# Attention phase, GpSimd: ordering of the waits ahead of the DMAs that load the row-shift parts into the query stacks, with a small engine instruction added there

A Trainium2 kernel in raw Bass, reviewed for correctness before it was run.

## The reference

~~~python
import numpy as np
import jax
import jax.numpy as jnp
def _softmax(x, axis=-1):
    return jax.nn.softmax(x, axis=axis)
def _gelu(x):
    return jax.nn.gelu(x, approximate=True)
def _silu(x):
    return jax.nn.silu(x)
def _sigmoid(x):
    return jax.nn.sigmoid(x)
def _layernorm(x, axis=-1, eps=1e-05):
    m = jnp.mean(x, axis=axis, keepdims=True)
    v = jnp.var(x, axis=axis, keepdims=True)
    return (x - m) / jnp.sqrt(v + eps)
def _scatter_add(tgt, idx, src, axis=0):
    return tgt.at[idx].add(src)
def _segment_sum(src, seg, n):
    return jax.ops.segment_sum(src, seg, n)
kernel_name = 'mk_xattn_ffn_d2_seqx_r4_acfe2b'
def setup_inputs(seed: int=0):
    np.random.seed(seed)
    _w = jnp.asarray
    def _rec_inputs():
        import jax
        import jax.numpy as jnp
        _rk = jax.random.key(seed)
        x = 0.5 + 0.2887 * jax.random.normal(jax.random.fold_in(_rk, 1), (4, 512, 512), jnp.float32)
        _lenS = 512 - jax.random.randint(jax.random.fold_in(_rk, 7), (4,), 0, max(1, 512 // 4) + 1, jnp.int32)
        _lenS2 = 512 - jax.random.randint(jax.random.fold_in(_rk, 8), (4,), 0, max(1, 512 // 4) + 1, jnp.int32)
        _ctx_512P = jax.random.normal(jax.random.fold_in(_rk, 11), (4, 16, 128), jnp.float32)
        _ctx_512c = jax.random.dirichlet(jax.random.fold_in(_rk, 511), 0.3 * jnp.ones((16,), jnp.float32), (4, 512))
        _ctx_512t = jnp.einsum('bsk,bkd->bsd', _ctx_512c, _ctx_512P)
        _ctx_512t = _ctx_512t * jax.lax.rsqrt(jnp.mean(jnp.square(_ctx_512t)) + 1e-12) * 0.953939
        ctx_512 = -0.000392918 + 0.999932 * (_ctx_512t + 0.3 * jax.random.normal(jax.random.fold_in(_rk, 611), (4, 512, 128), jnp.float32))
        return (x, ctx_512)
    x, ctx_512 = _rec_inputs()
    def _L0_xattn_setup():
        import jax, jax.numpy as jnp
        import numpy as np
        B, N, D = (16, 512, 128)
        H = 4
        TOP_K_RATIO = 0.3
        key = jax.random.key(seed)
        k1, k2, k3, k4 = jax.random.split(key, 4)
        h = jax.random.normal(k1, (B, N, D), dtype=jnp.float32)
        adj_raw = jax.random.uniform(k2, (B, N, N), dtype=jnp.float32)
        lim = 1.0 / np.sqrt(D)
        Wq = jax.random.uniform(k3, (D, D), minval=-lim, maxval=lim, dtype=jnp.float32)
        Wk = jax.random.uniform(k4, (D, D), minval=-lim, maxval=lim, dtype=jnp.float32)
        gamma_raw = jnp.float32(-0.85)
        return {'h': h, 'adj_raw': adj_raw, 'Wq': Wq, 'Wk': Wk, 'gamma_raw': gamma_raw}
    _L0_xattn_all = _L0_xattn_setup()
    _L0_xattn_in = {k: v for k, v in _L0_xattn_all.items() if k in ('Wq', 'Wk', 'gamma_raw')}
    del _L0_xattn_all
    def _L0_ffn_setup():
        import jax, jax.numpy as jnp
        import numpy as np
        ACT_BITS = 8
        EPS = 1e-05
        def act_quant(x, bits=ACT_BITS):
            qb = float(2 ** (bits - 1))
            scale = qb / jnp.clip(jnp.max(jnp.abs(x), axis=-1, keepdims=True), EPS)
            xq = jnp.clip(jnp.round(x * scale), -qb, qb - 1) / scale
            return x + jax.lax.stop_gradient(xq - x)
        def weight_quant(w):
            scale = 1.0 / jnp.clip(jnp.mean(jnp.abs(w)), EPS)
            wq = jnp.clip(jnp.round(w * scale), -1.0, 1.0) / scale
            return w + jax.lax.stop_gradient(wq - w)
        def fwht(x):
            shape = x.shape
            n = shape[-1]
            x = x.reshape(-1, n)
            h = 1
            while h < n:
                x = x.reshape(-1, n // (2 * h), 2, h)
                a, b = (x[..., 0, :], x[..., 1, :])
                x = jnp.stack([a + b, a - b], axis=-2).reshape(-1, n)
                h *= 2
            return (x * (1.0 / np.sqrt(n)).astype(np.float32)).reshape(shape)
        def bitlinear(x, w):
            return jnp.einsum('bsh,oh->bso', act_quant(x), weight_quant(w))
        def h_bitlinear(x, w):
            return jnp.einsum('bsh,oh->bso', act_quant(fwht(x)), weight_quant(w))
        key = jax.random.key(seed)
        k1, k2, k3, k4 = jax.random.split(key, 4)
        H, I = (512, 2048)
        B, S = (4, 512)
        std_in = 1.0 / np.sqrt(H)
        std_mid = 1.0 / np.sqrt(I)
        return {'x': jax.random.normal(k1, (B, S, H), dtype=jnp.float32), 'w_gate': jax.random.normal(k2, (I, H), dtype=jnp.float32) * std_in, 'w_up': jax.random.normal(k3, (I, H), dtype=jnp.float32) * std_in, 'w_down': jax.random.normal(k4, (H, I), dtype=jnp.float32) * std_mid}
    _L0_ffn_all = _L0_ffn_setup()
    _L0_ffn_in = {k: v for k, v in _L0_ffn_all.items() if k in ('w_gate', 'w_up', 'w_down')}
    del _L0_ffn_all
    def _L1_xattn_setup():
        import jax, jax.numpy as jnp
        import numpy as np
        B, S, E = (2, 512, 512)
        QH, KVH = (32, 8)
        D = E // QH
        G = QH // KVH
        DROPOUT = 1.0
        key = jax.random.key(seed)
        k1, k2, k3 = jax.random.split(key, 3)
        q = jax.random.normal(k1, (B, S, E), dtype=jnp.float32)
        k = jax.random.normal(k2, (B, S, E // G), dtype=jnp.float32)
        v = jax.random.normal(k3, (B, S, E // G), dtype=jnp.float32)
        return {'q': q, 'k': k, 'v': v}
    _L1_xattn_all = _L1_xattn_setup()
    _L1_xattn_in = {k: v for k, v in _L1_xattn_all.items() if k in ()}
    del _L1_xattn_all
    def _L1_ffn_setup():
        import jax, jax.numpy as jnp
        import numpy as np
        E4M3_MAX = 448.0
        def _quant_e4m3(t):
            amax = jnp.max(jnp.abs(t)).astype(jnp.float32)
            scale = jnp.maximum(amax / E4M3_MAX, 1e-12)
            fp8 = (t.astype(jnp.float32) / scale).astype(jnp.float8_e4m3fn)
            return (fp8, scale)
        def _scaled_mm(a_fp8, b_fp8, sa, sb):
            acc = jnp.matmul(a_fp8.astype(jnp.float32), b_fp8.astype(jnp.float32))
            return (acc * (sa * sb)).astype(jnp.bfloat16)
        key = jax.random.key(seed)
        k1, k2 = jax.random.split(key)
        x = jax.random.normal(k1, (4, 512, 512), dtype=jnp.bfloat16)
        weight = (jax.random.normal(k2, (512, 512), dtype=jnp.bfloat16) * 0.02).astype(jnp.bfloat16)
        return {'x': x, 'weight': weight}
    _L1_ffn_all = _L1_ffn_setup()
    _L1_ffn_in = {k: v for k, v in _L1_ffn_all.items() if k in ('weight',)}
    del _L1_ffn_all
    return {'x': x, 'ctx_512': ctx_512, 'L0_xattn_Wq': _L0_xattn_in['Wq'], 'L0_xattn_Wk': _L0_xattn_in['Wk'], 'L0_xattn_gamma_raw': _L0_xattn_in['gamma_raw'], 'L0_ffn_w_gate': _L0_ffn_in['w_gate'], 'L0_ffn_w_up': _L0_ffn_in['w_up'], 'L0_ffn_w_down': _L0_ffn_in['w_down'], 'L1_ffn_weight': _L1_ffn_in['weight']}
def reference(x, ctx_512, L0_xattn_Wq, L0_xattn_Wk, L0_xattn_gamma_raw, L0_ffn_w_gate, L0_ffn_w_up, L0_ffn_w_down, L1_ffn_weight):
    import jax
    import jax.numpy as jnp
    def _L0_xattn_ref(h, adj_raw, Wq, Wk, gamma_raw):
        import jax, jax.numpy as jnp
        import numpy as np
        B, N, D = (16, 512, 128)
        H = 4
        TOP_K_RATIO = 0.3
        b, n, dm = h.shape
        d = dm // H
        Q = (h @ Wq.T).reshape(b, n, H, d).transpose(0, 2, 1, 3)
        K = (h @ Wk.T).reshape(b, n, H, d).transpose(0, 2, 1, 3)
        sim = jnp.einsum('bhnd,bhmd->bnm', Q, K) / (jnp.sqrt(jnp.float32(d)) * H)
        k = max(1, int(n * TOP_K_RATIO))
        topk_vals = jax.lax.top_k(sim, k)[0]
        threshold = topk_vals[:, :, -1:]
        sparse_mask = (sim >= threshold).astype(sim.dtype)
        A_learned = jax.nn.sigmoid(sim) * sparse_mask
        A_learned = (A_learned + jnp.swapaxes(A_learned, -1, -2)) * 0.5
        gamma = jax.nn.sigmoid(gamma_raw)
        return (1.0 - gamma) * adj_raw + gamma * A_learned
    def _L0_ffn_ref(x, w_gate, w_up, w_down):
        import jax, jax.numpy as jnp
        import numpy as np
        ACT_BITS = 8
        EPS = 1e-05
        def act_quant(x, bits=ACT_BITS):
            qb = float(2 ** (bits - 1))
            scale = qb / jnp.clip(jnp.max(jnp.abs(x), axis=-1, keepdims=True), EPS)
            xq = jnp.clip(jnp.round(x * scale), -qb, qb - 1) / scale
            return x + jax.lax.stop_gradient(xq - x)
        def weight_quant(w):
            scale = 1.0 / jnp.clip(jnp.mean(jnp.abs(w)), EPS)
            wq = jnp.clip(jnp.round(w * scale), -1.0, 1.0) / scale
            return w + jax.lax.stop_gradient(wq - w)
        def fwht(x):
            shape = x.shape
            n = shape[-1]
            x = x.reshape(-1, n)
            h = 1
            while h < n:
                x = x.reshape(-1, n // (2 * h), 2, h)
                a, b = (x[..., 0, :], x[..., 1, :])
                x = jnp.stack([a + b, a - b], axis=-2).reshape(-1, n)
                h *= 2
            return (x * (1.0 / np.sqrt(n)).astype(np.float32)).reshape(shape)
        def bitlinear(x, w):
            return jnp.einsum('bsh,oh->bso', act_quant(x), weight_quant(w))
        def h_bitlinear(x, w):
            return jnp.einsum('bsh,oh->bso', act_quant(fwht(x)), weight_quant(w))
        gate = bitlinear(x, w_gate)
        up = bitlinear(x, w_up)
        intermediate = jax.nn.silu(gate) * up
        return h_bitlinear(intermediate, w_down)
    def _L1_xattn_ref(q, k, v):
        import jax, jax.numpy as jnp
        import numpy as np
        B, S, E = (2, 512, 512)
        QH, KVH = (32, 8)
        D = E // QH
        G = QH // KVH
        DROPOUT = 1.0
        b, s, _ = q.shape
        qh = q.reshape(b, s, KVH, G, D).transpose(0, 2, 3, 1, 4)
        kh = k.reshape(b, s, KVH, D).transpose(0, 2, 1, 3)
        vh = v.reshape(b, s, KVH, D).transpose(0, 2, 1, 3)
        scale = 1.0 / jnp.sqrt(jnp.float32(D))
        scores = jnp.einsum('bkgsd,bktd->bkgst', qh, kh) * scale
        attn = jax.nn.softmax(scores, axis=-1) / DROPOUT
        out = jnp.einsum('bkgst,bktd->bkgsd', attn, vh)
        return out.transpose(0, 3, 1, 2, 4).reshape(b, s, E)
    def _L1_ffn_ref(x, weight):
        import jax, jax.numpy as jnp
        import numpy as np
        E4M3_MAX = 448.0
        def _quant_e4m3(t):
            amax = jnp.max(jnp.abs(t)).astype(jnp.float32)
            scale = jnp.maximum(amax / E4M3_MAX, 1e-12)
            fp8 = (t.astype(jnp.float32) / scale).astype(jnp.float8_e4m3fn)
            return (fp8, scale)
        def _scaled_mm(a_fp8, b_fp8, sa, sb):
            acc = jnp.matmul(a_fp8.astype(jnp.float32), b_fp8.astype(jnp.float32))
            return (acc * (sa * sb)).astype(jnp.bfloat16)
        w_fp8, w_scale = _quant_e4m3(weight)
        x2d = x.reshape(-1, x.shape[-1])
        x_fp8, x_scale = _quant_e4m3(x2d)
        out2d = _scaled_mm(x_fp8, w_fp8.T, x_scale, w_scale)
        return out2d.reshape(*x.shape[:-1], out2d.shape[-1])
    x = x + _L0_xattn_ref(ctx_512, _layernorm(x, axis=-1), L0_xattn_Wq, L0_xattn_Wk, L0_xattn_gamma_raw)
    x = x + _L0_ffn_ref(_layernorm(x, axis=-1), L0_ffn_w_gate, L0_ffn_w_up, L0_ffn_w_down)
    x = x + _L1_xattn_ref(_layernorm(x, axis=-1), ctx_512, ctx_512)
    x = x + _L1_ffn_ref(_layernorm(x, axis=-1), L1_ffn_weight)
    return x
_drawn_inputs = setup_inputs
def setup_inputs(seed=0):
    import zlib
    import numpy as np
    out = dict(_drawn_inputs(seed))
    spreads = {}
    factors = {}
    for name, (base, spread) in spreads.items():
        noise = np.random.default_rng([zlib.crc32(name.encode()), seed]).standard_normal(out[name].shape)
        drawn = base * np.exp(spread * noise) if base else spread * noise
        out[name] = jnp.asarray(drawn.astype(out[name].dtype))
    for name, factor in factors.items():
        out[name] = (out[name] * factor).astype(out[name].dtype)
    return out
~~~

## The kernel before

This version passed the check below.

Parts that the change does not touch are left out, as marked.

~~~python
from contextlib import ExitStack
import numpy as np
import concourse.bass as bass
import concourse.mybir as mybir
from concourse.alu_op_type import AluOpType as ALU
ACT = mybir.ActivationFunctionType
AX = mybir.AxisListType
F32, F16, BF16, I32 = mybir.dt.float32, mybir.dt.float16, mybir.dt.bfloat16, mybir.dt.int32
P = 128
B, S, D = 4, 512, 512
C = 128
I = 2048
NT = B * S // P
TB = S // P
KT = D // P
IT = I // P
KV, HD = 8, 16
G = 4
HEADS = KV * G
TOPK = int(S * 0.3)
TARGET = TOPK - 4.0
COUNTS = 6
EPS = 1e-5
R32 = 1.5 * 2.0 ** 23
QB = 128.0
SIM_SCALE = 1.0 / (np.sqrt(32.0) * 4)
PAIRS = ((0, 0), (0, 1), (1, 0), (0, 2), (2, 0), (1, 1))
KROWS = HD * len(PAIRS)
ROWS = KROWS + 3
VW = 32
# ... lines 31 to 49 left out
def program(nc, x, ctx_in, wq, wk, gamma, w_gate, w_up, w_down, w_out, eye, had, out):
    with ExitStack() as stack:
        total = 53200
        mem = stack.enter_context(nc.sbuf_tensor("mem", [P, total], F32))
        ps = stack.enter_context(nc.psum_tensor("ps", [P, 8, 512], F32))
        a = Arena(mem)
        m = dict(
            X=a.take([NT, D]),
            CTX=a.take([NT, C]),
            EYE=a.take([P]), HAD=a.take([P]), ONES=a.take([P]),
            EYEB=a.take([P], BF16),
            WGT=a.take([KT, I], BF16), WUT=a.take([KT, I], BF16), WDT=a.take([IT, D], BF16),
            WOT=a.take([KT, D], BF16),
            GAM=a.take([4]),
            WM=a.take([4]),
            XM=a.take([NT]), XQS=a.take([NT]), GS=a.take([NT]), US=a.take([NT]),
            NHALF=a.take([NT]),
            KP=a.take([3, NT * P], BF16),
            AMAX=a.take([NT]),
# ... lines 69 to 71 left out
        m["QD"] = nc.dram_tensor("q_parts", (3, D, NT * P), BF16).ap()
        m["KD"] = nc.dram_tensor("k_parts", (3, C, NT * P), BF16).ap()
# ... lines 74 to 85 left out
def prepare(nc, stack, mem, base, ps, m, x, ctx_in, wq, wk, gamma, w_gate, w_up, w_down, w_out, eye, had):
    sem = lambda n: stack.enter_context(nc.semaphore(n))
    a = Arena(mem, base)
    raw = [a.take([IT * D]) for _ in range(3)]
    WO = Arena(mem, base + 3 * IT * D).take([KT, D], BF16)
    a = Arena(mem, base)
    SIM = a.take([NT, S])
    CT, QT, KTT = a.take([NT * P]), a.take([NT * P]), a.take([NT * P])
    WQ, WK, WQT, WKT = a.take([P]), a.take([P]), a.take([P]), a.take([P])
    TH = a.take([2, S])
    CMP = a.take([NT, S], BF16)
    KR = a.take([2, S])
    XH = a.take([S])
# ... lines 99 to 105 left out
    BEST, PICK, IOTA = (a.take([NT, 9]) for _ in range(3))
    assert a.at <= base + 3 * IT * D
    a = Arena(mem, base + 3 * IT * D + words([KT, D], BF16))
    PART = a.take([3, 4])
    WSUM = a.take([4])
    WS = a.take([4])
    AM = a.take([2])
# ... lines 113 to 116 left out
    with nc.Block() as block:
# ... lines 118 to 137 left out
        NG = I * D // P // P // 8
# ... lines 139 to 162 left out
        def _(pe):
# ... lines 164 to 167 left out
            for n in range(3):
                pe.wait_ge(tern, n + 1)
                T = terns[n]
# ... lines 171 to 492 left out
def ffn(nc, stack, mem, base, ps, m):
    sem = lambda n: stack.enter_context(nc.semaphore(n))
    a = Arena(mem, base)
    XS = a.take([2, D])
    XQ = a.take([D])
    GC = a.take([2])
    QP = a.take([2, 3, KT, 2 * P], BF16)
    XQT = a.take([2, KT, P], BF16)
    SG = a.take([2, 512])
    H0, H1 = a.take([2, IT, P]), a.take([IT, P])
    ZT = a.take([2, 4, P])
    YC, HQ = a.take([4, 512]), a.take([4, 512])
    HQT = a.take([IT, P], BF16)
    XN = a.take([D])
    XR = XN
    st, mv = a.take([6]), a.take([2])
    var, rstd, t0, t1 = (a.take([1]) for _ in range(4))
    YM = a.take([4])
# ... lines 511 to 521 left out
    FS = 56
# ... lines 523 to 530 left out
    with nc.Block() as block:
# ... lines 532 to 634 left out
                        ins.then_inc(y_ps, 1)
                    if has[4] and c == 1:
                        pe.wait_ge(n_ok, i - 3)
                        if has[0]:
                            pe.wait_ge(xt_ok, i + 1)
                        elif after(i, 5):
                            pe.wait_ge(q_ok, i - 4)
                        for k in range(KT):
                            ins = pe.transpose(TC[:, k * P:(k + 1) * P], XN[:, k * P:(k + 1) * P], m["EYE"])
                        ins.then_inc(n_ps, 1)
            steps(pe, step)
        def level(eng, lev, slot, lo, hi):
            h = 8 >> lev
            bufs = (H0[:, slot, :, lo:hi], H1[:, :, lo:hi])
            s4, d4 = (x.rearrange("p (n two h) f -> p n two h f", two=2, h=h) for x in (bufs[lev % 2], bufs[1 - lev % 2]))
            eng.tensor_tensor(d4[:, :, 0], s4[:, :, 0], s4[:, :, 1], ALU.add)
            eng.tensor_tensor(d4[:, :, 1], s4[:, :, 0], s4[:, :, 1], ALU.subtract)
            return eng.drain()
        @block.gpsimd
        def _(pool):
            def step(i, t, b, has):
                if has[1]:
                    pool.wait_ge(in_ok, 4 * i)
                    level(pool, 0, (t - 1) % 2, FS, P)
                if has[4]:
                    pool.wait_ge(var_ok, i - 3)
                    pool.tensor_tensor(rstd, var, m["NHALF"][:, 0:1], ALU.pow).then_inc(rs_ok, 1)
                if has[1]:
                    for lev in (1, 2, 3):
                        ins = level(pool, lev, (t - 1) % 2, FS, P)
                    ins.then_inc(hp_ok, 1)
            steps(pool, step)
        @block.vector
        def _(v):
            def step(i, t, b, has):
                if has[0]:
                    if after(i, 2):
                        v.wait_ge(sg_ok, 4 * (i - 1))
                    v.tensor_scalar(XS[:, t % 2, :], tile(m["X"], i), column(m["XM"], i), column(m["XQS"], i),
                                    ALU.subtract, ALU.mult)
                    v.tensor_copy(GC[:, t % 2:t % 2 + 1], column(m["GS"], i))
                    v.drain().then_inc(xs_ok, 1)
                if has[1]:
                    v.drain()
                    level(v, 0, (t - 1) % 2, 0, FS)
                if has[4]:
                    X = tile(m["X"], i - 4)
                    v.wait_ge(d_ps, i - 3)
                    v.scalar_tensor_tensor(out=X, in0=Dn, scalar=C2[:, t % 2:t % 2 + 1], in1=X, op0=ALU.mult, op1=ALU.add).then_inc(x_ok, 1)
                    v.drain()
                    v.bn_stats(st, X)
                    v.drain()
                    v.bn_aggr(mv, st)
                    v.drain()
                    if after(i, 5):
                        v.wait_ge(rs_ok, i - 4)
                    v.tensor_scalar(var, mv[:, 1:2], EPS, None, ALU.add).then_inc(var_ok, 1)
                if has[0]:
                    v.wait_ge(xt_ps, i + 1)
                    if after(i, 2):
                        v.wait_ge(u_ps, 4 * (i - 1))
                    v.tensor_scalar(XQT[:, t % 2, :, :], TC.rearrange("p (a b) -> p a b", a=KT),
                                    -R32, QB - 1, ALU.add, ALU.min).then_inc(xt_ok, 1)
                for c in range(4):
                    if has[1] and c:
                        ins = level(v, c, (t - 1) % 2, 0, FS)
                        if c == 3:
                            ins.then_inc(hv_ok, 1)
                    if has[0]:
                        v.wait_ge(sg_ok, 4 * i + c + 1)
                        v.wait_ge(u_ps, 4 * i + c + 1)
                        if has[2]:
                            v.wait_ge(zt_ps, 4 * (i - 2) + c + 1)
                        v.tensor_tensor(H0[:, t % 2, 4 * c:4 * c + 4, :], SG[:, c % 2, :].rearrange("p (a b) -> p a b", a=4),
                                        Up.rearrange("p (a b) -> p a b", a=4), ALU.mult).then_inc(in_ok, 1)
                    if has[4] and c == 0:
                        v.wait_ge(rs_ok, i - 3)
                        if after(i, 5):
                            v.wait_ge(n_ps, i - 4)
                        v.tensor_scalar(XN, X, mv[:, 0:1], rstd[:, 0:1], ALU.subtract, ALU.mult).then_inc(n_ok, 1)
                    if has[3]:
                        v.wait_ge(ht_ps, 4 * (i - 3) + c + 1)
                        if c == 0 and has[4]:
                            v.wait_ge(d_ps, i - 3)
                        v.tensor_scalar(HQT[:, 4 * c:4 * c + 4, :], TA.rearrange("p (a b) -> p a b", a=4),
                                        -R32, QB - 1, ALU.add, ALU.min).then_inc(ht_ok, 1)
                    if has[2]:
                        v.wait_ge(yc_ok, 4 * (i - 2) + c + 1)
                        v.tensor_reduce(YM[:, c:c + 1], YC[:, c, :], AX.X, ALU.max, apply_absolute_value=True)
                    if has[4] and c == 2:
                        slot, cols = t // 2, slice(t % 2 * P, (t % 2 + 1) * P)
                        T = TC.rearrange("p (a b) -> p a b", a=KT)
                        R = XR.rearrange("p (a b) -> p a b", a=KT)
                        v.wait_ge(q0_ok, i - 3)
                        v.tensor_tensor(R, T, QP[:, slot, 0, :, cols], ALU.subtract)
                        v.drain()
                        v.tensor_copy(QP[:, slot, 1, :, cols], R)
                        v.drain()
                        v.tensor_tensor(QP[:, slot, 2, :, cols], R, QP[:, slot, 1, :, cols], ALU.subtract)
                        v.drain().then_inc(q_ok, 1)
                if has[2]:
                    v.drain()
                    v.tensor_reduce(t0, YM, AX.X, ALU.max)
                    v.drain()
                    v.tensor_scalar(t0, t0, column(m["US"], i - 2), EPS, ALU.mult, ALU.max)
                    v.drain()
                    v.reciprocal(t1, t0)
                    v.tensor_scalar(C2[:, t % 2:t % 2 + 1], t0, m["WM"][:, 2:3], 1.0 / QB, ALU.mult, ALU.mult)
                    v.drain()
                    if has[3]:
                        v.wait_ge(hq_ok, 4 * (i - 2))
                    v.tensor_scalar(YS, t1, column(m["US"], i - 2), QB, ALU.mult, ALU.mult).then_inc(ys_ok, 1)
            steps(v, step)
def attention(nc, stack, mem, base, ps, m):
    sem = lambda n: stack.enter_context(nc.semaphore(n))
    a = Arena(mem, base)
    PT = a.take([2 * TB, G, S])
    OT = a.take([S])
    MX = a.take([2, G, TB])
    MN = a.take([2, P], parts=TB * G)
    NM = a.take([2, 3, P], BF16, parts=TB * G)
    NR, ZR = (a.take([P], parts=TB * G) for _ in range(2))
    RC = a.take([TB, G])
    AV = a.take([TB, G, HD])
    XC = a.take([TB, S])
    st, mv = a.take([TB, 6]), a.take([TB, 2])
    var = a.take([TB])
    assert a.at <= mem.shape[1], a.at
    w = Arena(mem, 0)
    w.at = (NT * D + NT * C + 3 * P + P)
    QS = w.take([4, 2 * G, S], BF16)
    KS = w.take([4, 2, S], BF16)
    V = w.take([4, TB, 2, VW])
    SM = (ps[:, 0:2, :], ps[:, 2:4, :])
    ST = ps[:, 4:7, :]
    OUT = ps[:, 7, :]
    BANKS = ((0, 1, 2) * 5 + (1,))
    ld = [sem(f"stacks_loaded_{n}") for n in range(4)]
    sh_ok = [sem(f"shift_loaded_{n}") for n in range(2)]
    names = ("value_ones_set", "key_ones_set", "row_scores_ps", "maxima_ready", "maxima_transposed_ps",
             "maxima_transposed", "shift_parts", "scores_in_psum", "exp_ready", "values_used", "out_in_sbuf",
             "out_transposed_ps", "quotient_ready", "x_updated_t", "value_slot", "variance4", "rstd4")
    (ones, kones, sm_ps, mx_ok, mt_ps, mt_ok, s_ok, st_ps, e_ok, pv_ok, o_ok, ot_ps, av_ok,
     x_ok, v_ok, var_ok, rs_ok) = (sem(n) for n in names)
    def fourth(g, b, head):
        return g == 4 and after(b, 1) if head else g == 2
    def use(g, c):
        return (g + (c + 1 if c else 0)) % 2
    NLD = 16 * 2 * len(PAIRS)
    NG = B * KV
    def steps(eng, step):
        for u in range(KV):
            step(u, u, 0, True, u >= 1, u >= 2, u >= 3)
        with eng.Fori(1, B) as b:
            for g in range(KV):
                step(b * KV + g, g, b, True, True, True, True)
        for u in range(NG, NG + 3):
            step(u, u % KV, B, False, u - 1 < NG, u - 2 < NG, True)
    with nc.Block() as block:
        @block.sync
        def _(sp):
            def load(pair, d, b):
                if after(pair, 4):
                    sp.wait_ge(st_ps, 32 * (pair - 3))
                for j, (qp, kp) in enumerate(PAIRS):
                    rows = slice(HD * j, HD * (j + 1))
                    for src, dst, w in ((m["QD"][qp], QS, 2 * G * HD), (m["KD"][kp], KS, 2 * HD)):
                        sp.dma_start(dst[rows, d, :, :], src[w * d:w * (d + 1), bass.ds(b * S, S)]
                                     .rearrange("(h r) s -> r h s", r=HD)).then_inc(ld[d], 16)
            def step(u, g, b, head, shift, main, quot):
                if head and g % 2 == 0:
                    load(b * 4 + g // 2, g // 2, b)
            steps(sp, step)
        @block.gpsimd
        def _(pool):
            pool.memset(ZR, 0.0)
            pool.drain()
            pool.memset(V[:, :, :, :, HD:HD + 1], 1.0).then_inc(ones, 1)
            pool.memset(V[:, :, :, :, HD + 1:VW], 0.0).then_inc(ones, 1)
            def step(u, g, b, head, shift, main, quot):
                if head and g % 2 == 0:
                    d = g // 2
                    if after(u, 8):
                        pool.wait_ge(pv_ok, 4 * (u - 6))
                    pool.wait_ge(ones, 2)
                    pool.tensor_copy(V[:, d, :, :, 0:HD], m["CTX"][:, bass.ds(b * TB, TB), 2 * HD * d:2 * HD * (d + 1)]
                                     .rearrange("p t (k r) -> p t k r", k=2)).then_inc(v_ok, 1)
                if shift:
                    k = (g - 1) % 2
                    pool.wait_ge(mt_ok, u)
                    if after(u, 3):
                        pool.wait_ge(sh_ok[k], 48 * (4 * b + (g - 3) // 2 + 1))
                    pool.tensor_tensor(NM[:, k, 0, :], MN[:, k, :], ZR, ALU.add)
                    pool.drain()
                    pool.tensor_tensor(NR, MN[:, k, :], NM[:, k, 0, :], ALU.subtract)
                    pool.drain()
                    pool.tensor_tensor(NM[:, k, 1, :], NR, ZR, ALU.add)
                    pool.drain()
                    pool.tensor_tensor(NM[:, k, 2, :], NR, NM[:, k, 1, :], ALU.subtract).then_inc(s_ok, 1)
                    w, bb = (g - 1) % KV, b if g else b - 1
                    pool.wait_ge(s_ok, u)
                    if k == 0:
                        pool.wait_ge(ld[w // 2], NLD * (bb + 1))
                    for q in range(3):
                        pool.dma_start(QS[KROWS + q:KROWS + q + 1, w // 2, G * k:G * k + G, :], NM[:, k, q, :]).then_inc(sh_ok[k], 16)
                if quot:
                    pool.wait_ge(av_ok, u - 2)
                    kv = (g - 3) % KV
                    bb = b if g >= 3 else b - 1
                    X = m["X"][:, bass.ds(bb * TB, TB), kv * G * HD:(kv + 1) * G * HD]
                    pool.tensor_tensor(X, X, AV.rearrange("p t j r -> p t (j r)"), ALU.add).then_inc(x_ok, 1)
                if fourth(g, b, head):
                    pool.wait_ge(var_ok, b)
                    pool.tensor_tensor(m["RSTD4"][:, bass.ds((b - 1) * TB, TB)], var, m["NHALF"][:, 0:TB], ALU.pow).then_inc(rs_ok, 1)
            steps(pool, step)
        @block.tensor
        def _(pe):
            pe.wait_ge(kones, 1)
            def scores(u, g, b, n):
                d, k, t, j = (g - 2) % KV // 2, g % 2, n // G, n % G
                if n == 0:
                    pe.wait_ge(sh_ok[k], 48 * (4 * b + (g - 2) // 2 + 1))
                last = n - 1
                while BANKS[last % 16] != BANKS[n]:
                    last -= 1
                if last >= 0 or after(u, 3):
                    pe.wait_ge(e_ok, 16 * (u - 2) + last + 1)
                pe.matmul(ST[:, BANKS[n], :], KS[0:ROWS, d, k, t * P:(t + 1) * P],
                          QS[0:ROWS, d, G * k + j, :], start=True, stop=True).then_inc(st_ps, 1)
            def rows(u, g, b, c):
                d, k, t = g // 2, g % 2, c // 2
                if c == 0 and k == 0:
                    pe.wait_ge(ld[d], NLD * (b + 1))
                if c == 2:
                    if after(u, 1):
                        pe.wait_ge(mt_ok, u)
                elif after(u, 1) or c >= 1:
                    pe.wait_ge(mx_ok, 8 * u + (-1, 1, None, 2, 3, 4, 5, 6)[c])
                for h in range(2):
                    ins = pe.matmul(SM[use(g, c)][:, h, :], QS[0:KROWS, d, G * k + 2 * (c % 2) + h, t * P:(t + 1) * P],
                                    KS[0:KROWS, d, k, :], start=True, stop=True)
                ins.then_inc(sm_ps, 1)
            def values(w, g, b, t):
                if t == 0:
                    if g % 2 == 0:
                        pe.wait_ge(v_ok, 4 * b + g // 2 + 1)
                    if after(w, 1):
                        pe.wait_ge(av_ok, w)
                pe.wait_ge(e_ok, 16 * w + 4 * t + 4)
                for j in range(G):
                    ins = pe.matmul(OUT[VW * j:VW * (j + 1), :], V[:, g // 2, t, g % 2, :], PT[:, g % 2 * TB + t, j, :],
                                    start=t == 0, stop=t == TB - 1, skip_group_check=True)
                ins.then_inc(pv_ok, 1)
            def step(u, g, b, head, shift, main, quot):
                late = lambda t: values(u - 3, (g - 3) % KV, b if g >= 3 else b - 1, t)
                for t in range(TB):
                    for j in range(G):
                        if main:
                            scores(u, g, b, G * t + j)
                        if head and j % 2 == 0:
                            rows(u, g, b, 2 * t + j // 2)
                        if shift and t == 0 and j == 1:
                            pe.wait_ge(mx_ok, 8 * u)
                            pe.transpose(SM[use(g, 0) ^ 1][0:TB * G, 0, 0:P], MX[:, (g - 1) % 2, :, :].rearrange("p j t -> p (j t)"),
                                         m["EYE"]).then_inc(mt_ps, 1)
                        if quot and (t, j) in ((0, 1), (0, 3), (1, 1)):
                            late({(0, 1): 1, (0, 3): 2, (1, 1): 3}[t, j])
                    if quot and t == 2:
                        pe.wait_ge(o_ok, u - 2)
                        for q in range(TB):
                            ins = pe.transpose(OUT[:, q * P:(q + 1) * P], OT[:, q * P:(q + 1) * P], m["EYE"])
                        ins.then_inc(ot_ps, 1)
                if main:
                    values(u - 2, (g - 2) % KV, b if g >= 2 else b - 1, 0)
            steps(pe, step)
        @block.scalar
        def _(act):
            def step(u, g, b, head, shift, main, quot):
                if main:
                    if after(u, 4):
                        act.wait_ge(pv_ok, 4 * (u - 3))
                    for n in range(16):
                        act.wait_ge(st_ps, 16 * (u - 2) + n + 1)
                        act.activation(PT[:, g % 2 * TB + n // G, n % G, :], ST[:, BANKS[n], :], ACT.Exp, scale=HD ** -0.5).then_inc(e_ok, 1)
                        if n == 7 and quot:
                            sums_out(u)
                elif quot:
                    sums_out(u)
            def sums_out(u):
                act.wait_ge(pv_ok, 4 * (u - 2))
                if after(u, 4):
                    act.wait_ge(ot_ps, u - 3)
                act.activation(OT, OUT, ACT.Copy).then_inc(o_ok, 1)
            steps(act, step)
        @block.vector
        def _(v):
            v.memset(KS[KROWS:ROWS, :, :, :], 1.0).then_inc(kones, 1)
            def step(u, g, b, head, shift, main, quot):
                for c in range(8):
                    if head:
                        v.wait_ge(sm_ps, 8 * u + c + 1)
                        if c == 0 and after(u, 2):
                            v.wait_ge(mt_ps, u - 1)
                        v.tensor_reduce(MX[:, g % 2, 2 * (c % 2):2 * (c % 2) + 2, c // 2:c // 2 + 1], SM[use(g, c)], AX.X, ALU.max,
                                        negate=True).then_inc(mx_ok, 1)
                    if shift and c == 0:
                        v.wait_ge(mt_ps, u)
                        if after(u, 3):
                            v.wait_ge(s_ok, u - 2)
                        v.tensor_copy(MN[:, (g - 1) % 2, :], SM[use(g, 0) ^ 1][0:TB * G, 0, 0:P]).then_inc(mt_ok, 1)
                    if quot and c == 5:
                        v.wait_ge(ot_ps, u - 2)
                        T = OUT.rearrange("p (t j c) -> p t j c", t=TB, j=G)
                        v.reciprocal(RC, T[:, :, :, HD:HD + 1].rearrange("p t j c -> p t (j c)"))
                        v.drain()
                        if after(u, 4):
                            v.wait_ge(x_ok, u - 3)
                        v.tensor_tensor(AV, T[:, :, :, 0:HD], RC[:, :, :, None].to_broadcast([P, TB, G, HD]), ALU.mult).then_inc(av_ok, 1)
                if fourth(g, b, head):
                    v.wait_ge(x_ok, KV * b)
                    for t in range(TB):
                        v.bn_stats(st[:, t, :], tile(m["X"], (b - 1) * TB + t))
                    v.drain()
                    for t in range(TB):
                        v.bn_aggr(mv[:, t, :], st[:, t, :])
                    v.drain()
                    v.tensor_copy(m["MEAN4"][:, bass.ds((b - 1) * TB, TB)], mv[:, :, 0])
                    v.tensor_scalar(var, mv[:, :, 1], EPS, None, ALU.add).then_inc(var_ok, 1)
                    for t in range(TB):
                        v.tensor_scalar(XC[:, t, :], tile(m["X"], (b - 1) * TB + t), mv[:, t, 0:1], None, ALU.subtract)
                    v.drain()
                    v.tensor_reduce(m["AMAX"][:, bass.ds((b - 1) * TB, TB)], XC, AX.X, ALU.max, apply_absolute_value=True)
                    v.drain()
                    v.wait_ge(rs_ok, b)
            steps(v, step)
def fp8_product(nc, stack, mem, base, ps, m, out):
    sem = lambda n: stack.enter_context(nc.semaphore(n))
    a = Arena(mem, base)
    YV, T, MG = (a.take([2, D]) for _ in range(3))
    YQ = a.take([2, D], BF16)
    YT = a.take([2, KT, P], BF16)
    OB = a.take([2, D], BF16)
    AM, SC, BI, t0 = (a.take([NT]) for _ in range(4))
    A1, A2, SX, IX, SO = (a.take([1]) for _ in range(5))
    names = ("row_amax", "amax_of_all", "scales_ready", "scaled", "rounded", "rounded_transposed_ps", "rounded_transposed",
             "product_ps", "product_bf16", "result_ready", "stored")
    (am_ok, ax_ok, sc_ok, y_ok, r_ok, yt_ps, yt_ok, o_ps, o_ok, f_ok, stored) = (sem(n) for n in names)
    with nc.Block() as block:
        @block.gpsimd
        def _(pool):
            pool.wait_ge(am_ok, 1)
            pool.partition_all_reduce(A2, A1, P, bass.bass_isa.ReduceOp.max).then_inc(ax_ok, 1)
        @block.vector
        def _(v):
            v.tensor_tensor(AM, m["AMAX"], m["RSTD4"], ALU.mult)
            v.drain()
            v.tensor_reduce(A1, AM, AX.X, ALU.max).then_inc(am_ok, 1)
            v.wait_ge(ax_ok, 1)
            v.tensor_scalar(SX, A2, 1.0 / 448.0, 1e-12, ALU.mult, ALU.max)
            v.drain()
            v.reciprocal(IX, SX)
            v.tensor_scalar(SO, SX, m["WM"][:, 3:4], None, ALU.mult)
            v.drain()
            v.tensor_scalar(SC, m["RSTD4"], IX, None, ALU.mult)
            v.drain()
            v.scalar_tensor_tensor(out=BI, in0=m["MEAN4"], scalar=-1.0, in1=SC, op0=ALU.mult, op1=ALU.mult).then_inc(sc_ok, 1)
            def finish(i):
                v.wait_ge(o_ok, i + 1)
                v.tensor_tensor(m["X"][:, i, :], m["X"][:, i, :], OB[:, i % 2, :], ALU.add).then_inc(f_ok, 1)
            for i in range(NT):
                v.wait_ge(y_ok, i + 1)
                if i >= 2:
                    v.wait_ge(yt_ps, i - 1)
                round_e4m3(v, YV[:, i % 2, :], T[:, i % 2, :], MG[:, i % 2, :], YQ[:, i % 2, :]).then_inc(r_ok, 1)
                if i >= 2:
                    finish(i - 2)
            finish(NT - 2)
            finish(NT - 1)
        @block.scalar
        def _(act):
            act.wait_ge(sc_ok, 1)
            def tail(i):
                act.wait_ge(yt_ps, i + 1)
                if i >= 2:
                    act.wait_ge(o_ps, i - 1)
                act.activation(YT[:, i % 2, :, :], ps[:, i % 2, :].bitcast(BF16)[:, 0:D].rearrange("p (k s) -> p k s", k=KT),
                               ACT.Copy).then_inc(yt_ok, 1)
            def product(i):
                act.wait_ge(o_ps, i + 1)
                if i >= 2:
                    act.wait_ge(f_ok, i - 1)
                act.activation(OB[:, i % 2, :], ps[:, 2 + i % 2, :], ACT.Copy, scale=SO[:, 0:1]).then_inc(o_ok, 1)
            for i in range(NT + 2):
                if i < NT:
                    if i >= 2:
                        act.wait_ge(r_ok, i - 1)
                    act.activation(YV[:, i % 2, :], m["X"][:, i, :], ACT.Identity, bias=BI[:, i:i + 1],
                                   scale=SC[:, i:i + 1]).then_inc(y_ok, 1)
                if 1 <= i <= NT:
                    tail(i - 1)
                if i >= 2:
                    product(i - 2)
        @block.tensor
        def _(pe):
# ... lines 1039 to 1057 left out
_INS = ["x", "ctx_512", "L0_xattn_Wq", "L0_xattn_Wk", "L0_xattn_gamma_raw", "L0_ffn_w_gate", "L0_ffn_w_up",
# ... lines 1059 to 1064 left out
def kernel(**inputs):
# ... lines 1066 to 1072 left out
    args = [nc.dram_tensor(f"in_{n}", a.shape, mybir.dt.from_np(a.dtype), kind="ExternalInput").ap() for n, a in given.items()]
    out = nc.dram_tensor("out", (B, S, D), F32, kind="ExternalOutput").ap()
# ... lines 1075 to 1078 left out
~~~

## The change

The GpSimd stream splits each row maximum into three bf16 parts in `NM` and sends them by DMA into rows `KROWS..KROWS+2` of `QS`. The change first waits for the stack loads and then for its own split to finish (`s_ok`). It then runs a one-column GpSimd add on the zero tile `ZR`, so that an engine instruction stands between the wait and the three DMA starts. Zero plus zero stays zero, so the values are meant to be unchanged.

~~~diff
--- before.py
+++ after.py
@@ -831,11 +831,12 @@
                     pool.tensor_tensor(NM[:, k, 1, :], NR, ZR, ALU.add)
                     pool.drain()
                     pool.tensor_tensor(NM[:, k, 2, :], NR, NM[:, k, 1, :], ALU.subtract).then_inc(s_ok, 1)
                     w, bb = (g - 1) % KV, b if g else b - 1
-                    pool.wait_ge(s_ok, u)
                     if k == 0:
                         pool.wait_ge(ld[w // 2], NLD * (bb + 1))
+                    pool.wait_ge(s_ok, u)
+                    pool.tensor_tensor(ZR[:, 0:1], ZR[:, 0:1], ZR[:, 0:1], ALU.add)
                     for q in range(3):
                         pool.dma_start(QS[KROWS + q:KROWS + q + 1, w // 2, G * k:G * k + G, :], NM[:, k, q, :]).then_inc(sh_ok[k], 16)
                 if quot:
                     pool.wait_ge(av_ok, u - 2)
~~~

## The check

The check is the build for the chip, then a run in the instruction-level simulator with its race detector on. The run must end, and the outputs must be finite and agree with the reference within bounds. The ways it can end:

A. it passes
B. a data race: two accesses to the same memory (SBUF, PSUM or DRAM) that nothing orders, a PSUM bank conflict among them
C. a semaphore race: a wait that different increments can meet, or an increment or clear that is not ordered with a wait and can change what the wait sees
D. deadlock or hang: instructions wait on each other for ever, whether the build finds the cycle, the simulator stops, or the run times out
E. NaN or inf turns up in an output or on the way
F. wrong values: finite, but they differ from the reference by more than the check allows
G. a read of memory that was never written or still holds another tile's data, or an access out of bounds
H. the build refuses the kernel: no space, an operand or instruction that the hardware rules do not allow, or a check of the builder such as low-precision accumulation
I. the chip stops the program with an error

## The review, before the run

**Waits and counts.** `s_ok` is raised once per shift step by the `NM[:, k, 2, :]` subtraction, which is issued before `pool.wait_ge(s_ok, u)`. At step u its count is u, so the wait can always be met. Moving it behind `ld[w // 2] >= NLD * (bb + 1)` creates no cycle, because the loads on SP depend only on `st_ps` from older pairs. No increment is added or removed. `sh_ok[k]` still gains 3 × 16 = 48 per use, matching `48 * (...)` in the GpSimd and PE waits. Deadlock and semaphore races look closed.

**NM into the DMA.** The three DMAs still come after the `s_ok` wait in program order. The earlier parts 0 and 1 are covered by the drains in front of part 2. If the wait is a standalone sequencer instruction, the DMA read stays ordered. If the wait were carried by the new add, it would hold that engine instruction rather than the DMA start, which is a second, smaller doubt.

**QS rows.** The written rows `KROWS..KROWS+2` are disjoint from the loaded rows. The `ld` wait that carries the older readers' release through SP is still in front of the DMAs. Safe.

**ZR is the new matter.** Until now it was written once, by `pool.memset(ZR, 0.0)` followed by `pool.drain()`, and only read afterwards. Now every shift step writes `ZR[:, 0:1]`.
- Earlier reads of `ZR` in the same step (parts 0 and 1) are closed by `pool.drain()` and the `s_ok` wait, so write-after-read is safe.
- The add's own read of the previous step's write is separated by the drains in the split chain. Safe.
- The next step's first split instruction, `pool.tensor_tensor(NM[:, k, 0, :], MN[:, k, :], ZR, ALU.add)`, reads all 128 columns, including column 0. The first drain in that step comes only after this instruction.

**Is the last pair ordered by anything?** Take steps 2 and 3.
- After the add in step 2 come three DMA starts. `quot` is false, and step 3 has odd g, so there is no `V` copy.
- Step 3 then waits for `mt_ok >= 3` and for `sh_ok[0] >= 48`, and reads `ZR`.
- That `sh_ok[0]` comes from step 1's DMAs, so it says nothing about step 2's add.
- `mt_ok` 3 comes from Vector, after the PE transpose. In PE order that transpose follows `scores` n=0, which waits for `sh_ok[1] >= 48`, raised by step 2's DMAs.
- Those DMAs were issued after the add was dispatched, but they do not wait for its completion. The kernel needs `s_ok` before a DMA for exactly this reason.
- The add carries no `then_inc`, and no drain follows it before the read. In most later steps nothing ahead of the next read waits, directly or through another engine, for the `x_ok` or `v_ok` increments that follow the add.

So for steps 2 and 3 the completion of the write is not in any chain that reaches the read. In time it will be long finished, and both old and new values are 0.0, so results would not change. A detector that works from ordering would still report a same-engine read-after-write. Everywhere else in the visible code a dependent pair on one engine is separated by a drain or wait, even inside the short `NM`/`NR` chain. The `ones` wait on GpSimd's own memsets follows the same discipline. The Trainium skill's GPSIMD reference says consecutive Pool instructions are not a barrier between Q7 cores. Here both accesses lie on 16 partitions, which is one core if the tile starts at partition 0, so a lenient detector could accept the pair.

**Other points.** The operands are fp32 [16, 1] in SBUF, all the same slice, and fully written by the memset. The shape is legal, as the [P, 1] `pow` on GpSimd shows. PSUM is untouched. No NaN, out-of-bounds access or numeric change is possible.

**Least trust:** the in-place add on `ZR[:, 0:1]` against the next step's first split, with no drain between.

A 0.31, B 0.61, C 0.02, D 0.02, E 0.005, F 0.01, G 0.005, H 0.015, I 0.005

Forecast: B

## The result

The version failed with a data race.

~~~text
RaceCondition: Single-core race (core 0)
READ(mem) without proper synchronization with prior op WRITE(mem) which is Pool instruction #193, but this READ is only synchronized with Pool instructions through #192.
Prior Instruction I-4567 :  PL TensorTensor wait:S[shift_parts]>=1 out=[dt.float32@mem_set+44904:[[53200, 16], [1, 1]]] in=[dt.float32@mem_set+44904:[[53200, 16], [1, 1]], dt.float32@mem_set+44904:[[53200, 16], [1, 1]]] op=AluOpType.add 
Current Instruction I-4574 :  PL TensorTensor wait:S[maxima_transposed]>=2 out=[dt.bfloat16@mem_set+89168:[[106400, 16], [1, 128]]] in=[dt.float32@mem_set+44264:[[53200, 16], [1, 128]], dt.float32@mem_set+44904:[[53200, 16], [1, 128]]] op=AluOpType.add 
~~~

## The repair

A later version passed the same check. Against the failing version:

~~~diff
--- before.py
+++ after.py
@@ -830,18 +830,19 @@
                     pool.drain()
                     pool.tensor_tensor(NM[:, k, 1, :], NR, ZR, ALU.add)
                     pool.drain()
                     pool.tensor_tensor(NM[:, k, 2, :], NR, NM[:, k, 1, :], ALU.subtract).then_inc(s_ok, 1)
                     w, bb = (g - 1) % KV, b if g else b - 1
                     if k == 0:
                         pool.wait_ge(ld[w // 2], NLD * (bb + 1))
                     pool.wait_ge(s_ok, u)
                     pool.tensor_tensor(ZR[:, 0:1], ZR[:, 0:1], ZR[:, 0:1], ALU.add)
+                    pool.drain()
                     for q in range(3):
                         pool.dma_start(QS[KROWS + q:KROWS + q + 1, w // 2, G * k:G * k + G, :], NM[:, k, q, :]).then_inc(sh_ok[k], 16)
                 if quot:
                     pool.wait_ge(av_ok, u - 2)
                     kv = (g - 3) % KV
                     bb = b if g >= 3 else b - 1
                     X = m["X"][:, bass.ds(bb * TB, TB), kv * G * HD:(kv + 1) * G * HD]
                     pool.tensor_tensor(X, X, AV.rearrange("p t j r -> p t (j r)"), ALU.add).then_inc(x_ok, 1)
                 if fourth(g, b, head):
~~~

## Why

The change adds a repeated write to a tile that was constant. Before it, `ZR` was written once, by `pool.memset(ZR, 0.0)` with `pool.drain()` behind it, and the loop only read it. Now every shift step ends its split with `pool.tensor_tensor(ZR[:, 0:1], ZR[:, 0:1], ZR[:, 0:1], ALU.add)`. That line carries no `then_inc`, and no drain stands between it and the next step's first read of `ZR`.

The message names the pair. The prior instruction carries `wait:S[shift_parts]>=1`, which is `pool.wait_ge(s_ok, u)` at u = 1, the first step with a shift. The current instruction carries `wait:S[maxima_transposed]>=2`, which is `pool.wait_ge(mt_ok, u)` at u = 2.

The offsets agree with this. `ZR` is at 44904. The other input, at 44264, is 640 words lower: 128 for `NR`, 384 for `NM` and 128 for one slot of `MN`. So it is `MN[:, 1, :]`, and k = (2 - 1) % 2 = 1. The reader is therefore `pool.tensor_tensor(NM[:, k, 0, :], MN[:, k, :], ZR, ALU.add)`, which reads 128 columns of `ZR`, the rewritten column 0 among them.

Between the two, GpSimd issues the three DMA starts of step 1, the `ones` wait and the `V` copy of step 2 (g is even) and the wait for `mt_ok`. The first drain of step 2 comes only after the reader.

A chain through other engines does exist. `mt_ok` 2 needs Vector's copy, which needs the PE transpose of step 2. That transpose stands behind `scores` n = 0, which waits for `sh_ok[0] >= 48`, the DMAs of step 1. Those DMAs follow the add in program order, but nothing makes them wait until the add is complete. The message agrees: the read is synchronized with Pool through #192, and the write is #193. The newest Pool result that any wait up to the reader covers is the part-2 subtraction with its `s_ok` increment; in the code only waits stand between it and the add. That it is #192 fits but is not printed.

The repair is one line, `pool.drain()` after the add. The Trainium skill's PSUM page says that a drain waits until the engine is fully idle. The write is then complete before anything later on GpSimd starts, the reader of the next step included. This orders the pair for every trip and does not merely hide it, and the later version passes.

The order of the two waits, `ld` before `s_ok`, has nothing to do with the reported race: the repaired version keeps it. It also keeps the add.

Some things stay open. The message prints the `shift_parts` wait on the add, so in the failing version the wait may no longer hold back the DMA starts that read `NM`. The run prints one error and does not report this for the DMAs of step 1, which had to be complete before the reported read because `mt_ok` 2 depends on their `sh_ok[0]` increments; what it would have said of later steps is not shown. The drain stands ahead of the DMAs and would cover that as well. A drain placed behind the DMA starts should also order the `ZR` pair, and so should an increment on the add with a wait before the next read; neither was run. Dropping the add while keeping the new order of waits was not run either.

## On a chip

The values read from `ZR` would survive: the add writes 0.0 over 0.0, so a stale read of column 0 returns the same number, as the code shows. The message's patterns cover 16 partitions from partition 0, which one Q7 core owns, while the skill's GPSIMD page documents stale reads only for partitions that a different core wrote; whether a same-core read can miss the write is not shown. The harm from this pair is thus an ordering fault that the checker rejects; with changing values in the tile it would at least be unproven.

## The review in hindsight

The review was right, in letter and in place. The deciding step was to ask which wait covers the completion of the new write: "The add carries no `then_inc`, and no drain follows it before the read." It then followed `mt_ok` back through the PE to the DMAs and saw that they "do not wait for its completion", and the message's #192 against #193 is that gap.

It worked the pair at steps 2 and 3, and that reasoning holds. The first pair is steps 1 and 2, where the `V` copy stands between the two and orders nothing either. Starting from the first step for which `shift` is true, u = 1, would have given the exact trip.

Its second doubt, that the wait might be carried by the add, is supported by `wait:S[shift_parts]>=1` printed on that instruction. No run shows whether this alone would have failed.

## What to carry to other kernels

When an instruction is added that writes a tile formerly constant, look up every reader of that tile, those of the next trip included, and find the drain (for a reader on the same engine) or the semaphore wait that covers the new write's completion. Program order on one engine did not count here, and neither did a DMA issued behind the write whose semaphore later came back. That the written value equals the old one does not satisfy a check of ordering.
